# A change to a kernel

A Trainium2 kernel in raw Bass. Each change is traced through the code before it is run; then its result is given, and at the end why.

## The inputs

From the reference program:

~~~python
kernel_name = 'mk_xattn_seq_d4_seqx_r8_687a22'
~~~

The reference program's inputs, by name, type and shape:

~~~text
x: float32 [4, 256, 256]
ctx_2048: float32 [4, 64, 256]
mask_BxS2_ik0: int32 [4, 64]
mask_BxS2_bf1: bool [4, 64]
L0_xattn_q_w: float32 [256, 256]
L0_xattn_q_b: float32 [256]
L0_xattn_kv_w: float32 [256, 512]
L0_xattn_kv_b: float32 [512]
L0_xattn_out_w: float32 [256, 256]
L0_xattn_out_b: float32 [256]
L0_xattn_postnorm_w: float32 [256]
L0_xattn_mlp_w1: float32 [256, 1024]
L0_xattn_mlp_b1: float32 [1024]
L0_xattn_mlp_w2: float32 [1024, 256]
L0_xattn_mlp_b2: float32 [256]
L1_xattn_ln1_scale: float32 [256]
L1_xattn_ln1_offset: float32 [256]
L1_xattn_wq1: float32 [256, 2048]
L1_xattn_bq1: float32 [2048]
L1_xattn_wk1: float32 [256, 2048]
L1_xattn_bk1: float32 [2048]
L1_xattn_wv1: float32 [256, 2048]
L1_xattn_bv1: float32 [2048]
L1_xattn_wo1: float32 [2048, 256]
L1_xattn_bo1: float32 [256]
L1_xattn_bias_k1: float32 [1, 1, 16, 128]
L1_xattn_bias_v1: float32 [1, 1, 16, 128]
L1_xattn_ln2_scale: float32 [256]
L1_xattn_ln2_offset: float32 [256]
L1_xattn_wq2: float32 [256, 2048]
L1_xattn_bq2: float32 [2048]
L1_xattn_wk2: float32 [256, 2048]
L1_xattn_bk2: float32 [2048]
L1_xattn_wv2: float32 [256, 2048]
L1_xattn_bv2: float32 [2048]
L1_xattn_wo2: float32 [2048, 256]
L1_xattn_bo2: float32 [256]
L1_xattn_bias_k2: float32 [1, 1, 16, 128]
L1_xattn_bias_v2: float32 [1, 1, 16, 128]
L1_xattn_ln_mlp_scale: float32 [256]
L1_xattn_ln_mlp_offset: float32 [256]
L1_xattn_w_fc1: float32 [256, 1024]
L1_xattn_b_fc1: float32 [1024]
L1_xattn_w_fc2: float32 [1024, 256]
L1_xattn_b_fc2: float32 [256]
L2_xattn_ln1_w: float32 [256]
L2_xattn_ln1_b: float32 [256]
L2_xattn_q_w: float32 [256, 256]
L2_xattn_q_b: float32 [256]
L2_xattn_k_w: float32 [256, 256]
L2_xattn_k_b: float32 [256]
L2_xattn_v_w: float32 [256, 256]
L2_xattn_v_b: float32 [256]
L2_xattn_cproj_w: float32 [256, 256]
L2_xattn_cproj_b: float32 [256]
L2_xattn_ln2_w: float32 [256]
L2_xattn_ln2_b: float32 [256]
L2_xattn_fc_w: float32 [256, 1024]
L2_xattn_fc_b: float32 [1024]
L2_xattn_proj_w: float32 [1024, 256]
L2_xattn_proj_b: float32 [256]
L3_xattn_ln1_scale: float32 [256]
L3_xattn_ln1_offset: float32 [256]
L3_xattn_wq1: float32 [256, 2048]
L3_xattn_bq1: float32 [2048]
L3_xattn_wk1: float32 [256, 2048]
L3_xattn_bk1: float32 [2048]
L3_xattn_wv1: float32 [256, 2048]
L3_xattn_bv1: float32 [2048]
L3_xattn_wo1: float32 [2048, 256]
L3_xattn_bo1: float32 [256]
L3_xattn_bias_k1: float32 [1, 1, 16, 128]
L3_xattn_bias_v1: float32 [1, 1, 16, 128]
L3_xattn_ln2_scale: float32 [256]
L3_xattn_ln2_offset: float32 [256]
L3_xattn_wq2: float32 [256, 2048]
L3_xattn_bq2: float32 [2048]
L3_xattn_wk2: float32 [256, 2048]
L3_xattn_bk2: float32 [2048]
L3_xattn_wv2: float32 [256, 2048]
L3_xattn_bv2: float32 [2048]
L3_xattn_wo2: float32 [2048, 256]
L3_xattn_bo2: float32 [256]
L3_xattn_bias_k2: float32 [1, 1, 16, 128]
L3_xattn_bias_v2: float32 [1, 1, 16, 128]
L3_xattn_ln_mlp_scale: float32 [256]
L3_xattn_ln_mlp_offset: float32 [256]
L3_xattn_w_fc1: float32 [256, 1024]
L3_xattn_b_fc1: float32 [1024]
L3_xattn_w_fc2: float32 [1024, 256]
L3_xattn_b_fc2: float32 [256]
~~~

## The kernel

This version passes the check below. Parts that the changes do not touch are left out, as marked.

~~~python
import numpy as np
from contextlib import ExitStack
import concourse.bass as bass
from concourse import mybir
F32 = mybir.dt.float32
F32R = mybir.dt.float32r
I32 = mybir.dt.int32
U8 = mybir.dt.uint8
ACT = mybir.ActivationFunctionType
ALU = mybir.AluOpType
AX = mybir.AxisListType
P = 128
D = 256
DH = D // P
B = 4
S = 256
C = 64
TOK = B * S
TILES = TOK // P
H = 16
# ... lines 21 to 26 left out
VO = HD + 1
# ... lines 28 to 33 left out
COLS = {}
def _col(name, n):
    COLS[name] = (sum(w for _, w in COLS.values()), n)
for _v in ("bk", "bv", "bias_k", "bias_v"):
    for _l, _i in ATTN:
        _col(f"{_l}_{_v}{_i}", H)
# ... lines 40 to 57 left out
NCOLS = sum(w for _, w in COLS.values())
# ... lines 59 to 75 left out
def build(nc, t):
    ctx = ExitStack()
    with ctx:
        def sb(name, shape, dt=F32):
            return ctx.enter_context(nc.sbuf_tensor(name, shape, dt))
        def sem(name):
            return ctx.enter_context(nc.semaphore(name))
        x = sb("x", [P, TILES, D])
        ctxT = sb("ctxT", [P, 2, DH, B * C])
        cols = sb("cols", [P, NCOLS])
        brow = sb("brow", [P, len(ROWS), D])
        ident = sb("ident", [P, P])
        ones = sb("ones", [P, P])
# ... lines 89 to 103 left out
        kinT = arena[:, 2048:4608].rearrange("p (d b n) -> p d b n", d=DH, b=B)
        w0 = arena[:, 4608:5632].rearrange("p (w d n) -> p w d n", w=2, d=DH)
# ... lines 106 to 130 left out
        Q0 = first_q[:, :].rearrange("p (m j e n) -> p m j e n", m=2, j=4, e=2)
# ... lines 132 to 155 left out
        def pT0(n):
            k = n % 8
            if k < 4:
                return early_slots[:, k, :]
            if k == 4:
                return arena[:, 1024:1024 + VT0 * P]
            at = 2 * 4 * KEYS0 + (k - 5) * VT0 * P
            return late_slots[:, at:at + VT0 * P]
        mx = sb("mx", [P, 2, H])
        mx2 = sb("mx2", [P, 2, H])
        sm = sb("sm", [P, 2, H])
        rinv = sb("rinv", [P, 2, H])
        nb = sb("nb", [P, 2, 2])
        qT2 = arena[:, 4096:5120].rearrange("p (k m n) -> p k m n", k=2, m=4)
        on = arena[:, 5120:5632].rearrange("p (k n) -> p k n", k=2)
        oT = sb("oT", [P, 2, DH, P])
        hid = arena[:, 0:4096].rearrange("p (k f n) -> p k f n", k=2, f=FT)
        hidL = arena_r[:, 0:4096].rearrange("p (k f n) -> p k f n", k=2, f=FT)
        hidH = arena_r[:, 5632:9728].rearrange("p (k f n) -> p k f n", k=2, f=FT)
        ps = ctx.enter_context(nc.psum_tensor("ps", [P, 8, 512], F32))
        spare_k = nc.dram_tensor("spare_k", (B, 2, 2, P, KEYS0), F32).ap()
        spare_q = nc.dram_tensor("spare_q", (B, 2, 2, P, S), F32).ap()
        in_vec = sem("in_vec")
        in_vw0 = sem("in_vw0")
# ... lines 180 to 185 stand in the diff
        in_l2 = sem("in_l2")
        in_ring = [sem(f"in_ring{i}") for i in range(RING)]
        stored = sem("stored")
        pool_set = sem("pool_set")
        consts_ready = sem("consts_ready")
        mask_ready = sem("mask_ready")
        kvd_ready = sem("kvd_ready")
        xb_ready = sem("xb_ready")
        proj_ps = sem("proj_ps")
        proj_act = sem("proj_act")
        proj_dve = sem("proj_dve")
        s0_ps = sem("s0_ps")
# ... lines 198 to 203 stand in the diff
        row_set = sem("row_set")
        w0_scaled = sem("w0_scaled")
        base_ps = sem("base_ps")
        base_copied = sem("base_copied")
        hl_ready = sem("hl_ready")
        v0_ps = sem("v0_ps")
        v0_ready = sem("v0_ready")
        pv0_ps = sem("pv0_ps")
        o0_ready = sem("o0_ready")
        rinv0_ready = sem("rinv0_ready")
        w0_pool = sem("w0_pool")
        t0_ps = sem("t0_ps")
        pt0_ready = sem("pt0_ready")
        kv_ps = sem("kv_ps")
        k_ready = sem("k_ready")
        k_rest = sem("k_rest")
        v_ready = sem("v_ready")
        g_ready = sem("g_ready")
        u_ready = sem("u_ready")
        wq_ready = sem("wq_ready")
        vpart_ready = sem("vpart_ready")
        vacc_ready = sem("vacc_ready")
# ... lines 226 to 271 left out
        def col(name, i=0, n=1):
            at = COLS[name][0] + i
            return cols[:, at:at + n]
        PASSES = ((0, 0), (0, 1), (1, 0))
        HALF = H // 2 * C
        def up_slot(l, b, f):
            if b == 0 and l > 0:
                bank, half = (((2, 4, 5, 6) if l == 2 else (0, 1, 2, 5))[f // 2], f % 2)
            else:
                bank, half = f // 2, f % 2
            return ps[:, bank, half * 256:(half + 1) * 256]
        TURN_M = ((7, 7), (7, 7), (4, 2), (7, 7))
        SCORES = ((0, 1), (2, 5))
        def turn_bank(l, b):
            return TURN_M[l][b] if b < 2 else 4
        JOBS = [("kc", m) for m in range(4)] + [("vc", b) for b in range(B)]
        NJ = len(JOBS)
        def step0(n):
            return n // 16, 4 * (n // 8 % 2) + n % 4, n // 4 % 2
        def base0_out(t):
            bank = 7 - t if t < 4 else 7
            return ps[:, bank, 0:S] if t % 2 else ps[:, bank, 0:KEYS0]
        def v0_out(b, j):
            if j < 2:
                return ps[:, 7 if b else 3, 256 * j:256 * j + 256]
# ... lines 297 to 311 stand in the diff
                sp.dma_start(w1[:, :, :], t["w1"][l]).then_inc(in_w1, 16)
                sp.dma_start(w2[:, :, :], t["w2"][l]).then_inc(in_w2, 16)
            def load_keys(a):
                if a >= 2:
                    sp.wait_ge(wq_ready, (a - 1) * H)
                sp.dma_start(lnb[:, a % 2, :, 0:D], t["lnb"][a]).then_inc(in_ln, 16)
                for h in range(H):
                    n = a * H + h
                    if n >= RING:
                        sp.wait_ge(vw_ps, n - RING + 1)
                        sp.wait_ge(vpart_ready, n - RING + 1)
                    sp.dma_start(ring[:, n % RING, :], t["heads"][a, h]).then_inc(in_ring[n % RING], 16)
            def spread0(b, m):
                q = 2 * b + m
# ... lines 326 to 332 stand in the diff
                    sp.wait_ge(mask_ready, 1)
                    sp.wait_ge(row_set, 32)
                sp.dma_start(K0[96:97, m, :, 0:C].bitcast(F32),
                             mask0[96:97, b * C:(b + 1) * C].bitcast(F32).unsqueeze(1).broadcast_to([1, 4, C]))\
                    .then_inc(in_k0[m], 16)
                sp.wait_ge(hl_out[0], 16 * (q + 1))
# ... lines 339 to 351 stand in the diff
            sp.wait_ge(pool_set, 1)
# ... lines 353 to 359 stand in the diff
            sp.dma_start(x[:, :, :], t["x"]).then_inc(in_w0, 16)
            sp.dma_start(brow[:, :, :], t["brow"]).then_inc(in_w0, 16)
            load_mlp(0)
            for b in range(1, B):
                spread0(b, 0)
                spread0(b, 1)
            sp.wait_ge(s0_ps, TILES * PAIRS)
            load_keys(0)
            load_mlp(1)
            load_keys(1)
            sp.wait_ge(vw_ps, 2 * H)
            sp.wait_ge(vpart_ready, 2 * H)
            sp.dma_start(wp2, t["wp2"]).then_inc(in_l2, 16)
            sp.dma_start(vw2, t["vw2"]).then_inc(in_l2, 16)
            sp.wait_ge(rows_done, rows_before("M1"))
            sp.dma_start(ctxD, t["ctxD"]).then_inc(in_l2, 16)
            load_mlp(2)
            sp.wait_ge(rows_done, rows_before("M2"))
            load_keys(2)
            load_mlp(3)
            load_keys(3)
            for b in range(B):
                sp.wait_ge(rows_done, rows_before("M3") + b + 1)
                sp.dma_start(t["out"][b], x[:, 2 * b:2 * b + 2, :]).then_inc(stored, 16)
            sp.wait_ge(stored, 16 * B)
        @block.gpsimd
        def _(pool):
            g = nc.gpsimd
            g.memset(ones[:, :], 1.0).then_inc(pool_set, 1)
            g.memset(V0, 0.0).then_inc(pool_set, 1)
            g.memset(ident[:, :], 0.0).then_inc(pool_set, 1)
            g.memset(e16q[:, :], 0.0).then_inc(pool_set, 1)
            pool.wait_ge(pool_set, 4)
            g.affine_select(out=ident[:, :], in_=ident[:, :], compare_op=ALU.not_equal, fill=1.0,
                            base=0, pattern=[[-1, P]], channel_multiplier=1).then_inc(pool_set, 1)
            g.memset(e16q[:, :].rearrange("p (q r) -> p q r", q=4)[:, :, HD:HD + 1], 1.0).then_inc(pool_set, 1)
            g.memset(lnb[:, :, 1, D:D + 1], 1.0).then_inc(pool_set, 1)
            pool.wait_ge(pool_set, 7)
# ... lines 398 to 422 left out
            def split_weights(l, j):
                c, high = j // 2, j % 2 == 0
                part = slice(c % 2 * 512, c % 2 * 512 + 512)
                two = slice(2 * (c - 4), 2 * (c - 4) + 2)
                w = w1[:, c // 2, part] if c < 4 else w2[:, two, :]
                wH = w1H[:, c // 2, part] if c < 4 else w2H[:, two, :]
                wL = w1L[:, c // 2, part] if c < 4 else w2L[:, two, :]
# ... lines 430 to 443 left out
            for n in range(TILES * PAIRS):
                pool.wait_ge(rinv0_ready, n + 1)
                w = prob0[:, n % 4, :].rearrange("p (e c) -> p e c", e=2)
                g.tensor_tensor(w, w, rinv[:, n % 2, 0:2].unsqueeze(2).broadcast_to([P, 2, KEYS0]), ALU.mult)\
# ... lines 448 to 459 left out
            def tokens(a):
                for n in range(TILES):
# ... lines 462 to 470 left out
                    g.tensor_tensor(pm, pm, rinv[:, k, 0:H // 2].unsqueeze(2).broadcast_to([P, H // 2, C]), ALU.mult)\
# ... lines 472 to 535 left out
        @block.tensor
        def _(pe):
            mm = nc.tensor.matmul
            def project():
                for n, (kind, i) in enumerate(JOBS):
# ... lines 541 to 543 left out
                    if kind == "kc":
                        for d in range(DH):
                            mm(o[:, 0:B * C], wp2[:, d, 512 + i * P:512 + (i + 1) * P], ctxT[:, 0, d, :],
                               start=(d == 0), stop=False)
                        mm(o[:, 0:B * C], e16q[:, :], mask2[:, :], start=False, stop=True).then_inc(proj_ps, 1)
                    else:
                        for d in range(DH):
                            m = mm(o[:, 0:D], ctxD[:, d, i, :], vw2[:, 0, d, :], start=(d == 0), stop=(d == 1))
                        m.then_inc(proj_ps, 1)
            def turn_m(l, b):
# ... lines 554 to 557 left out
                for d in range(DH):
                    for u in range(2):
                        at = d * 256 + u * P
                        last = nc.tensor.transpose(ps[:, turn_bank(l, b), at:at + P],
                                                   z[:, k, u, d * P:(d + 1) * P], ident[:, :])
                last.then_inc(zmT_ps, 1)
            def up(l, b, fs):
# ... lines 565 to 569 left out
                for f in fs:
                    if b >= 1 and f % 2 == 0:
                        pe.wait_ge(hid_ready, (n - 1) * FT + f + 2)
                    block = slice(f * P, (f + 1) * P)
                    o = up_slot(l, b, f)
                    for d in range(DH):
                        mm(o, w1H[:, d, block], hH[:, k, d, :], start=(d == 0), stop=False)
                        mm(o, w1H[:, d, block], hL[:, k, d, :], start=False, stop=False)
                        last = mm(o, w1L[:, d, block], hH[:, k, d, :], start=False, stop=(d == 1))
                    last.then_inc(f1_ps, 1)
                    if f == FT // 2 - 1 and 1 <= b < B - 1:
                        turn_m(l, b + 1)
            def down(l, b):
                n, k = l * B + b, b % 2
                if b == 0:
                    pe.wait_ge(w_split, 8 * l + 8)
                else:
                    pe.wait_ge(rows_done, rows_before(f"M{l}") + b)
                for u in range(2):
                    at = slice(u * P, (u + 1) * P)
                    for f in range(FT):
                        if u == 0 and f % 2 == 0:
                            pe.wait_ge(hidL_ready, (n * FT + f) // 2 + 1)
                        o = ps[:, 5 + u, 0:D]
                        mm(o, hidH[:, k, f, at], w2H[:, f, :], start=(f == 0), stop=False)
                        mm(o, hidH[:, k, f, at], w2L[:, f, :], start=False, stop=False)
                        last = mm(o, hidL[:, 1 - k, f, at], w2H[:, f, :], start=False, stop=(f == FT - 1))
                last.then_inc(f2_ps, 1)
            def attend0():
                N = TILES * PAIRS
                def base(t):
# ... lines 601 to 606 stand in the diff
                    last.then_inc(base_ps, 1)
                def values_of(b, j):
                    o = v0_out(b, j)
                    if j < 2:
                        for v in range(2):
                            for d in range(DH):
                                at = C * j + v * P
                                last = mm(o[:, v * P:(v + 1) * P], kinT[:, d, b, at:at + P], vw0[:, d, :, j, :],
                                          start=(d == 0), stop=(d == 1))
                    else:
                        for d in range(DH):
                            mm(o[0:C, 0:P], kinT[:, d, b, S:KEYS0], vw0[:, d, :, 0, :], start=(d == 0), stop=(d == 1))
                            last = mm(o[C:P, 0:P], kinT[:, d, b, 0:C], vw0[:, d, :, 1, :], start=(d == 0), stop=(d == 1))
                    last.then_inc(v0_ps, 1)
                def scores(n):
                    b, r, u = step0(n)
                    m, j = r // 4, r % 4
                    if n == 0:
                        pe.wait_ge(row_set, 32)
                    if n % 8 == 0:
                        pe.wait_ge(in_k0[m], 64 * (b + 1))
                        pe.wait_ge(in_q0[m], 96 * (b + 1))
# ... lines 629 to 632 left out
                    for e in range(2):
                        last = mm(ps[:, 2 * (n % 2) + e, 0:KEYS0], Q0[0:97, m, j, e, u * P:(u + 1) * P],
                                  K0[0:97, m, j, :], start=True, stop=True)
                    last.then_inc(s0_ps, 1)
                def turn(n):
                    pe.wait_ge(w0_pool, n + 1)
                    if n == 0:
                        pe.wait_ge(hl_ready, 4)
# ... lines 641 to 646 left out
                def values(n):
                    pe.wait_ge(pt0_ready, n + 4)
                    if n % 16 == 0:
                        pe.wait_ge(v0_ready, 3 * (n // 16) + 3)
                    if n % 8 == 0 and n > 0:
                        pe.wait_ge(o0_ready, n // 8)
                    for c in range(VT0):
                        for i in range(n, n + 4):
                            b, r, u = step0(i)
                            at = slice(32 * (r % 4), 32 * (r % 4) + 32)
                            last = mm(ps[at, 6, u * P:(u + 1) * P], V0[:, b, c, r, :], pT0(i)[:, c * P:(c + 1) * P],
                                      start=(c == 0), stop=(c == VT0 - 1))
                    last.then_inc(pv0_ps, 1)
                def output(g):
                    if g == 0:
                        pe.wait_ge(in_w0, 16 * 4)
                    pe.wait_ge(o0_ready, 2 * (g // 2 + 1))
                    bank = 6 if g == TILES - 2 else 7
                    for d in range(DH):
                        last = mm(ps[:, bank, 256:512], oT0[:, g // 2 % 2, g % 2, d, :], ow0[:, d, :],
                                  start=(d == 0), stop=(d == 1))
                    last.then_inc(o_ps, 1)
# ... lines 669 to 679 stand in the diff
                        if more:
                            pe.wait_ge(hl_ready, t + 2)
                        output(2 * (b - 1))
                    elif step == 6 and b >= 1:
                        pe.wait_ge(rows_done, 2 * (b - 1) + 1)
                        output(2 * (b - 1) + 1)
                    elif step == 8 and more:
                        if b >= 1:
                            pe.wait_ge(rows_done, 2 * b)
                        else:
                            pe.wait_ge(hl_ready, t + 2)
                        base(t + 2)
                    elif step == 10 and more:
                        pe.wait_ge(hl_ready, t + 3)
                        base(t + 3)
                    elif step == 12 and more:
                        pe.wait_ge(hl_ready, t + 4)
                        values_of(b + 1, 0)
                        values_of(b + 1, 1)
                    elif step == 14 and more:
                        pe.wait_ge(v0_ready, 3 * (b + 1) + 2)
                        values_of(b + 1, 2)
                for t in range(4):
                    base(t)
                pe.wait_ge(in_vw0, 16)
# ... lines 705 to 710 stand in the diff
                    if 3 <= i < N + 3:
                        turn(i - 3)
                    if i >= 7 and i % 4 == 3:
                        values(i - 7)
                    if i < N:
                        aside(i % 16, i // 16)
                    if i == N - 1:
                        turn_m(0, 0)
                    elif i == N:
                        pe.wait_ge(p0_ready, N - 1)
                        up(0, 0, range(0, 4))
                    elif i == N + 1:
                        pe.wait_ge(p0_ready, N)
                        turn_m(0, 1)
                        up(0, 0, range(4, FT))
                output(TILES - 2)
                pe.wait_ge(hm_ready, 2)
                output(TILES - 1)
            def heads_kv(a, h):
                n = a * H + h
                k, w = n % 2, ring[:, n % RING, :]
                pe.wait_ge(in_ring[n % RING], 16 * (n // RING + 1))
# ... lines 733 to 735 left out
                for d in range(DH):
                    mm(ps[:, k, 0:B * C], w[:, d * P:(d + 1) * P], ctxT[:, 0, d, :], start=(d == 0), stop=(d == 1))
                for d in range(DH):
                    last = mm(ps[:, k, 256:512], w[:, 256 + d * P:256 + (d + 1) * P], ctxT[:, h % 2, d, :],
                              start=(d == 0), stop=(d == 1))
                last.then_inc(kv_ps, 1)
            def turn_z(tile, n):
                k, at = tile % 2, 256 if tile == 1 else 0
# ... lines 744 to 746 left out
                for d in range(DH):
                    last = nc.tensor.transpose(ps[:, 7, at + d * P:at + (d + 1) * P],
                                               z[:, k, 0, d * P:(d + 1) * P], ident[:, :])
                last.then_inc(zT_ps, 1)
            def keys(a, seq):
                l, i = ATTN[a]
                def products(h):
# ... lines 754 to 759 left out
                    for d in range(DH):
                        for p, (c, e) in enumerate(PASSES):
                            last = mm(ps[:, 2 + k, d * B * C:(d + 1) * B * C], wq[:, k, c, d * P:(d + 1) * P], KT[:, k, e, :],
# ... lines 763 to 770 left out
                    for g in range(2):
                        last = mm(ps[:, 4 + k, g * D:(g + 1) * D], VT[:, k, g * P:(g + 1) * P],
# ... lines 773 to 781 left out
            def tokens(a, seq):
                base = seq * TILES
                pe.wait_ge(a_act, H * (a + 1))
                def constant_row():
                    pe.wait_ge(vacc_ready, H * (a + 1))
                    mm(ps[:, 6, 0:D], ones[:, :], vacc[:, :], start=True, stop=False)
                    mm(ps[:, 6, 0:D], ones[0:1, :], bo[:, a, :], start=False, stop=True).then_inc(crow_ps, 1)
                def scores(g):
# ... lines 790 to 794 left out
                    elif g >= 2:
                        pe.wait_ge(s_used, n - 1)
                    sl = slice(2 * (b % 2), 2 * (b % 2) + 2)
                    for half in range(2):
                        cols_of = slice(4 * half, 4 * half + 4)
                        for d in range(DH):
                            last = mm(ps[:, SCORES[k][half], :], hT[:, k, d, 0:P],
# ... lines 802 to 814 left out
                def output(g):
# ... lines 816 to 821 left out
                    for c in range(PAIRS):
                        last = mm(ps[:, 6, 0:D], pT[:, k, c, :], VW[:, b, c, :], start=(c == 0), stop=(c == PAIRS - 1))
# ... lines 824 to 828 left out
                for i in range(1, TILES + 1):
# ... lines 830 to 838 left out
                    elif a % 2 == 1:
# ... lines 840 to 854 left out
            def attend2(seq):
# ... lines 856 to 861 left out
                def queries(g):
# ... lines 863 to 865 left out
                    for m in range(4):
                        for d in range(DH):
                            last = mm(ps[:, 4, m * P:(m + 1) * P], wp2[:, d, m * P:(m + 1) * P], hT[:, g % 2, d, 0:P],
                                      start=(d == 0), stop=(d == 1))
                    last.then_inc(q_ps, 1)
                def scores(g):
                    k, b = g % 2, g // 2
                    pe.wait_ge(q_ready, g + 1)
                    for m in range(4):
                        last = mm(ps[:, m, 0:4 * C], qT2[:, k, m, :], KC[:, m, b, :], start=True, stop=True)
# ... lines 876 to 884 left out
                def values(g):
                    n, k, b = base + g, g % 2, g // 2
                    pe.wait_ge(pT_act, n + 1)
                    for r in range(PAIRS):
                        at = 256 + r % 4 * 2 * VO
                        last = mm(ps[:, r // 4, at:at + 2 * VO], pT[:, k, r, :],
                                  VC[:, b, r, :, :].rearrange("p e c -> p (e c)"), start=True, stop=True)
                    last.then_inc(pv_ps, 1)
                def output(g):
                    pe.wait_ge(oT_ready, g + 1)
                    for d in range(DH):
                        last = mm(ps[:, 3, 256:512], oT[:, g % 2, d, :], vw2[:, 1, d, :], start=(d == 0), stop=(d == 1))
# ... lines 897 to 917 left out
                for i in range(TILES + 3):
# ... lines 919 to 935 left out
                        turn_m(2, 0)
                    elif i == TILES + 1:
                        pe.wait_ge(hid_ready, 2 * B * FT + 2)
                        turn_m(2, 1)
                        up(2, 0, range(4, FT))
                    if i < TILES + 2:
                        turns(i + 2, i - 2)
                    if i == TILES:
                        up(2, 0, range(0, 4))
            def mlp(l):
                base = l * B
                for i in range(1, B + 1):
                    if i == 1 and l == 2:
                        up(l, i, range(0, 6))
                        pe.wait_ge(rows_done, rows_before(f"M{l}"))
                        up(l, i, range(6, FT))
                    elif i < B:
                        up(l, i, range(FT))
                    elif l % 2 == 0:
                        pe.wait_ge(hid_ready, (base + B - 1) * FT + 4)
                        heads_kv(l, 0)
                        heads_kv(l, 1)
# ... lines 958 to 963 stand in the diff
            keys(0, 0)
            tokens(0, 0)
            keys(1, 1)
            tokens(1, 1)
            mlp(1)
            attend2(2)
            mlp(2)
            keys(2, 3)
            tokens(2, 3)
            keys(3, 4)
            tokens(3, 4)
            mlp(3)
        def job_out(eng, copy, n):
            kind, i = JOBS[n]
            o = ps[:, n % 7, :]
            if kind == "kc":
                c = COLS["L2_k_b"][0] + i
                for j in range(4):
                    at = slice(32 * j, 32 * j + 32)
                    last = copy(KC[at, i, :, j * C:(j + 1) * C], o[at, 0:B * C].rearrange("p (b n) -> p b n", b=B),
                                cols[at, c:c + 1])
                return last
            ov = o[:, 0:D].rearrange("p (r e c) -> p r e c", r=PAIRS, e=2)
            copy(VC[0:C, i, :, 0, 0:HD], ov[0:C, :, 0, :], None)
            return copy(VC[C:P, i, :, 1, 0:HD], ov[C:P, :, 1, :], None)
        @block.scalar
        def _(act):
            a_ = nc.scalar.activation
            def copy(out, in_, bias):
                if bias is None:
                    return a_(out, in_, ACT.Copy)
                return a_(out, in_, ACT.Identity, bias=bias)
            act.wait_ge(pool_set, 1)
            a_(mx2[:, 0, 0:1], ones[:, 0:1], ACT.Exp)
            act.wait_ge(in_vec, 64)
            def base0(t):
                m, w = t // 2 % 2, t % 2
# ... lines 1001 to 1007 stand in the diff
                   bias=qb0[:, m:m + 1] if w else col("L0_k_b", m)).then_inc(base_copied, 1)
            def values_of0(b, j):
                act.wait_ge(v0_ps, 3 * b + max(j, 1) + 1)
                o = v0_out(b, j)
                if j < 2:
                    last = a_(V0[:, b, 3 * j:3 * j + 2, :, HD * j:HD * j + HD],
                              o.rearrange("p (t r c) -> p t r c", t=2, r=PAIRS), ACT.Copy)
                else:
                    a_(V0[0:C, b, 2, :, 0:HD], o[0:C, 0:P].rearrange("p (r c) -> p r c", r=PAIRS), ACT.Copy)
                    last = a_(V0[C:P, b, 2, :, HD:2 * HD], o[C:P, 0:P].rearrange("p (r c) -> p r c", r=PAIRS), ACT.Copy)
                last.then_inc(v0_ready, 1)
            def exp0(n):
                act.wait_ge(nb_ready, n + 1)
                if n >= 2:
                    act.wait_ge(rinv0_ready, n - 1)
                if n >= 4:
                    act.wait_ge(t0_ps, n - 3)
                for e in range(2):
                    last = a_(prob0[:, n % 4, e * KEYS0:(e + 1) * KEYS0], ps[:, 2 * (n % 2) + e, 0:KEYS0], ACT.Exp,
                              bias=nb[:, n % 2, e:e + 1], scale=-1.0, accum_out=sm[:, n % 2, e:e + 1])
                last.then_inc(p0_ready, 1)
            def values0(half):
# ... lines 1030 to 1035 left out
            def turned_o(n, bias, at):
                k = n % 2
                act.wait_ge(oT_ps, n + 1)
                for d in range(DH):
                    last = a_(oT[:, k, d, :], ps[:, 7, at + d * P:at + (d + 1) * P], ACT.Identity, bias=col(bias, d))
                last.then_inc(oT_ready, 1)
            MLP = (("L0_postnorm_w", "zero", "L0_mlp_b1", ACT.Gelu_apprx_tanh),
                   ("L1_ln_mlp_scale", "L1_ln_mlp_offset", "L1_b_fc1", ACT.Gelu),
                   ("L2_ln2_w", "L2_ln2_b", "L2_fc_b", ACT.Gelu_apprx_tanh),
                   ("L3_ln_mlp_scale", "L3_ln_mlp_offset", "L3_b_fc1", ACT.Gelu))
            def turned_m(l, b):
                n, k = l * B + b, b % 2
                scale, offset, _, _ = MLP[l]
                act.wait_ge(zmT_ps, n + 1)
                for dst in (hT, hH):
                    for d in range(DH):
                        last = a_(dst[:, k, d, :], ps[:, turn_bank(l, b), d * 256:(d + 1) * 256], ACT.Identity,
                                  scale=col(scale, d), bias=col(offset, d))
                last.then_inc(hm_ready, 1)
            def gelus(l, b, fs):
                n = l * B + b
                _, _, bias, gelu = MLP[l]
                for f in fs:
                    if f % 2 == 0:
                        act.wait_ge(f1_ps, n * FT + f + 2)
                    a_(hidH[:, b % 2, f, :], up_slot(l, b, f), gelu, bias=col(bias, f))
                    a_(hid[:, (b + 1) % 2, f, :], up_slot(l, b, f), gelu, bias=col(bias, f)).then_inc(hid_ready, 1)
                    if f == FT // 2 - 1 and 1 <= b < B - 1:
                        turned_m(l, b + 1)
# ... lines 1065 to 1079 stand in the diff
                        values_of0(b + 1, 1)
                    elif step == 14:
                        values_of0(b + 1, 2)
                if i == N - 1:
                    turned_m(0, 0)
                elif i == N + 1:
                    gelus(0, 0, range(0, 4))
                    turned_m(0, 1)
                elif i == N + 2:
                    gelus(0, 0, range(4, FT))
                if i >= 11 and i % 8 == 3:
                    values0(i // 8 - 1)
            def plus_one(n):
                at = 256 if n % TILES == 1 else 0
                act.wait_ge(zT_ps, n + (2 if n % TILES == 0 else 1))
                a_(hT[:, n % 2, :, 0:P], ps[:, 7, at:at + D].rearrange("p (d n) -> p d n", d=DH), ACT.Identity,
                   bias=ones[:, 0:1]).then_inc(h_ready, 1)
            def scaled(n, scale, offset, bank=7):
                k = n % 2
                act.wait_ge(zT_ps, n + 1)
                for d in range(DH):
                    last = a_(hT[:, k, d, 0:P], ps[:, bank, d * P:(d + 1) * P], ACT.Identity,
                              scale=col(scale, d), bias=col(offset, d))
# ... lines 1103 to 1108 left out
            def keys(a, seq):
# ... lines 1110 to 1112 left out
                for step in range(H + 1):
                    n = a * H + step
                    k = n % 2
                    if step < H:
# ... lines 1117 to 1125 left out
                        a_(vpart[:, k, :], ring[:, n % RING, WO:WO + D], ACT.Copy, scale=col(f"{l}_bias_v{i}", step))\
                            .then_inc(vpart_ready, 1)
                    if step >= 1:
                        n, h = n - 1, step - 1
# ... lines 1130 to 1137 left out
                    if step == 1:
# ... lines 1139 to 1170 left out
            def attend2(seq):
# ... lines 1172 to 1178 left out
                for i in range(TILES + 2):
# ... lines 1180 to 1199 left out
                    elif i == TILES:
# ... lines 1201 to 1204 left out
            keys(0, 0)
            tokens(0, 0)
            keys(1, 1)
            tokens(1, 1)
            mlp(1)
            attend2(2)
            mlp(2)
            keys(2, 3)
            tokens(2, 3)
            keys(3, 4)
            tokens(3, 4)
            mlp(3)
        @block.vector
        def _(dve):
            v = nc.vector
            steps = [0]
            def link(ins):
                steps[0] += 1
                ins.then_inc(dve_step, 1)
                dve.wait_ge(dve_step, steps[0])
            def copy(out, in_, bias):
                if bias is None:
# ... lines 1227 to 1233 stand in the diff
            at_k, at_bias = COLS["L1_bk1"][0], COLS["L1_bias_k1"][0]
            v.tensor_tensor(kvd[:, :, :].rearrange("p w n -> p (w n)"), cols[:, at_k:at_k + 8 * H],
                            cols[:, at_bias:at_bias + 8 * H], ALU.subtract).then_inc(kvd_ready, 1)
            link(v.tensor_copy(mask_f[:, :], mask_i[:, :]))
            v.tensor_scalar(mask0[:, :], mask_f[:, :], 0.0, -MASKED, ALU.is_equal, ALU.mult)
            link(v.tensor_copy(mask2[:, :], mask_u[:, :]))
            v.tensor_scalar(mask2[:, :], mask2[:, :], 0.0, MASKED, ALU.is_equal, ALU.mult).then_inc(mask_ready, 1)
            def split0(t):
                m, w = t // 2 % 2, t % 2
                at = slice(KEYS0, KEYS0 + S) if w else slice(0, KEYS0)
                dve.wait_ge(base_copied, t + 1)
# ... lines 1245 to 1251 stand in the diff
                if n >= 2:
                    dve.wait_ge(p0_ready, n - 1)
                j = 2 * (n % 2)
                v.tensor_reduce(nb[:, n % 2, :], ps[:, j:j + 2, 0:KEYS0], AX.X, ALU.min).then_inc(nb_ready, 1)
            def copy0(n):
                dve.wait_ge(t0_ps, n + 1)
                if n >= 8:
                    dve.wait_ge(pv0_ps, (n - 8) // 4 + 1)
                v.tensor_copy(pT0(n), ps[:, 4:6, :].rearrange("p q n -> p (q n)")[:, 0:VT0 * P]).then_inc(pt0_ready, 1)
            def invert0(n):
                k = n % 2
                dve.wait_ge(p0_ready, n + 1)
                if n >= 2:
                    dve.wait_ge(w0_pool, n - 1)
                v.reciprocal(rinv[:, k, 0:2], sm[:, k, 0:2]).then_inc(rinv0_ready, 1)
            def rows0(g):
                dve.wait_ge(o_ps, g + 1)
                dve.wait_ge(xb_ready, g + 1)
                bank = 6 if g == TILES - 2 else 7
                v.tensor_tensor(x0[:, g, :], ps[:, bank, 256:512], x0[:, g, :], ALU.add).then_inc(rows_done, 1)
            def spread(src, k, u, rms):
                if rms:
# ... lines 1274 to 1285 left out
                    last = spread(src[:, 2 * b + u, :], b % 2, u, rms)
                last.then_inc(var_ready, 1)
            def mlp_z(l, b):
                src, rms = (x0, True) if l == 0 else (x, False)
                k = b % 2
                if b >= 2:
                    dve.wait_ge(zmT_ps, l * B + b - 1)
                elif l >= 1:
                    dve.wait_ge(zT_ps, (1, 2, 4)[l - 1] * TILES + TILES - 1 + b)
                dve.wait_ge(rstd_ready, norms_before(f"M{l}") + b + 1)
                for u in range(2):
                    last = normalise(z[:, k, u, :], src[:, 2 * b + u, :], k, u, rms)
                last.then_inc(zm_ready, 1)
            def mlp_split(l, b):
                dve.wait_ge(hm_ready, l * B + b + 1)
                v.tensor_tensor(hL[:, b % 2, :, :], hT[:, b % 2, :, :], hH[:, b % 2, :, :].bitcast(F32), ALU.subtract)\
                    .then_inc(hs_ready, 1)
            N = TILES * PAIRS
            for i in range(N + 3):
                step, b = i % 16, i // 16
                if step in (5, 7) and 1 <= b < B:
                    rows0(2 * (b - 1) + (0 if step == 5 else 1))
                if i < N:
# ... lines 1309 to 1315 stand in the diff
                if i == 50:
                    dve.wait_ge(rows_done, 2)
                    mlp_spread(0, 0)
                elif i == 52:
                    dve.wait_ge(rows_done, 4)
                    mlp_spread(0, 1)
                elif i in (56, 58):
                    mlp_z(0, (i - 56) // 2)
                elif i == N:
                    mlp_split(0, 0)
            def weights(a, h):
                l, i = ATTN[a]
                n = a * H + h
                k = n % 2
                dve.wait_ge(in_ring[n % RING], 16 * (n // RING + 1))
                if h == 0:
                    dve.wait_ge(g_ready, a + 1)
                link(v.tensor_tensor_reduce(sq[:, :], ring[:, n % RING, 2 * D:WO], lnb[:, a % 2, 1, :], 1.0 / D, 0.0,
                                            ALU.mult, ALU.add, rho[:, k:k + 1]))
                dve.wait_ge(u_ready, n + 1)
                if n >= 2:
                    dve.wait_ge(a_ps, n - 1)
                link(v.tensor_scalar(wq[:, k, 0, :], u[:, k, :], rho[:, k:k + 1], None, ALU.add))
# ... lines 1339 to 1404 left out
            def tokens(a, seq):
                base = seq * TILES
                def softmax(g):
# ... lines 1408 to 1411 left out
                    part = [slice(0, H // 2), slice(H // 2, H)]
                    def of(stats, half):
                        return stats[:, k, part[half]].unsqueeze(2).broadcast_to([P, H // 2, C])
                    for half in range(2):
# ... lines 1416 to 1419 left out
                        link(v.tensor_reduce(mx[:, k, part[half]], main[half], AX.X, ALU.max))
# ... lines 1421 to 1429 left out
                    v.tensor_reduce(sm[:, k, part[0]], pm[0], AX.X, ALU.add)
                    dve.wait_ge(e_ready, n + 1)
                    link(v.tensor_reduce(sm[:, k, part[1]], pm[1], AX.X, ALU.add))
# ... lines 1433 to 1440 left out
                for g in range(TILES):
# ... lines 1442 to 1448 left out
                    elif a % 2 == 1 and g == TILES - 2:
# ... lines 1450 to 1452 left out
                    elif a % 2 == 1 and g == TILES - 1:
# ... lines 1454 to 1463 left out
            def attend2(seq):
# ... lines 1465 to 1470 left out
                def queries(g):
                    dve.wait_ge(q_ps, g + 1)
                    v.tensor_tensor(qT2[:, g % 2, :, :], ps[:, 4, :].rearrange("p (m n) -> p m n", m=4),
                                    col("L2_q_b", 0, 4).unsqueeze(2).broadcast_to([P, 4, P]), ALU.add)\
                        .then_inc(q_ready, 1)
                def values(g):
# ... lines 1477 to 1481 left out
                    v.tensor_tensor(on[:, k, :].rearrange("p (q h c) -> p q h c", q=2, h=PAIRS), o[:, :, :, 0:HD],
                                    rk.unsqueeze(3).broadcast_to([P, 2, PAIRS, HD]), ALU.mult).then_inc(on_ready, 1)
                tile_z("L2", base + 2, 2)
                queries(0)
                for i in range(TILES + 3):
# ... lines 1487 to 1490 left out
                    if i < TILES:
# ... lines 1492 to 1496 left out
                        v.tensor_tensor(pm, main, mj.unsqueeze(3).broadcast_to([P, 4, 4, C]), ALU.subtract)\
# ... lines 1498 to 1514 left out
                    elif i == TILES - 2:
# ... lines 1516 to 1518 left out
                    elif i == TILES - 1:
# ... lines 1520 to 1547 left out
def _layout(i):
    i = {k.replace("_xattn_", "_"): np.asarray(v) for k, v in i.items()}
# ... lines 1550 to 1553 left out
    kinT = _halves(np.ascontiguousarray(kin.reshape(B * KEYS0, D).T)).reshape(P, DH, B, KEYS0)
# ... lines 1555 to 1557 left out
    cols = np.zeros((P, NCOLS), f)
    for name, (at, n) in COLS.items():
# ... lines 1560 to 1563 left out
        elif name == "L0_v_b":
            v = kvb[:, 1].reshape(n, P).T
        elif name == "L2_q_b":
            v = _padded_bias(i[name], 1.0)
        elif name == "L2_k_b":
# ... lines 1569 to 1571 left out
        cols[:, at:at + n] = v
    brow = np.stack([i[r] for r in ROWS])
    heads = np.zeros((4, H, P, WIDTH), f)
    for a, (l, k) in enumerate(ATTN):
# ... lines 1576 to 1581 left out
    return {
        "ctxT": np.stack([_halves(cT), _halves(cTs)], axis=1),
        "ctxD": _halves(cD).reshape(P, DH, B, 2 * C),
        "kinT": kinT,
        "x": np.ascontiguousarray(i["x"].reshape(TILES, P, D).transpose(1, 0, 2)),
        "cols": cols,
# ... lines 1588 to 1590 left out
        "w0": np.stack([_halves(np.ascontiguousarray(kvw[:, :, 0])), _halves(i["L0_q_w"])], axis=1),
# ... lines 1592 to 1601 left out
def kernel(**inputs):
# ... lines 1603 to 1610 left out
    t["mask_i"] = t["mask_i"].broadcast_to([P, B * C])
    t["brow"] = t["brow"].unsqueeze(0).broadcast_to([P, len(ROWS), D])
    t["lnb"] = [t["lnb"][a].unsqueeze(0).broadcast_to([P, 2, D]) for a in range(4)]
# ... lines 1614 to 1618 left out
~~~

## The check

Each version is built for the chip and then run in the instruction-level simulator with its race detector on. The run must end, and the outputs must be finite and agree with the reference within bounds. A version can fail by a data race, a semaphore race, a deadlock, NaN or inf, wrong values, a read of memory that it has not written, or a refusal by the build. The simulator fills memory that was never written with NaN and refuses most reads of bytes that still belong to an earlier tile.

## Change 1, to the kernel above

~~~diff
--- before.py
+++ after.py
@@ -180,6 +180,7 @@
         in_kin = sem("in_kin")
         in_w0 = sem("in_w0")
         in_base = sem("in_base")
+        in_w0q = sem("in_w0q")
         in_w1 = sem("in_w1")
         in_w2 = sem("in_w2")
         in_ln = sem("in_ln")
@@ -198,6 +199,7 @@
         nb_ready = sem("nb_ready")
         p0_ready = sem("p0_ready")
         hl_out = [sem(f"hl_out{i}") for i in range(2)]
+        q_out = sem("q_out")
         in_k0 = [sem(f"in_k0_{i}") for i in range(2)]
         in_q0 = [sem(f"in_q0_{i}") for i in range(2)]
         q0_set = sem("q0_set")
@@ -297,15 +299,24 @@
             return ps[:, 7 if b else 2, 0:P]
         block = ctx.enter_context(nc.Block())
         SEQ = (0, 1, 3, 4)
+        def spread_q(eng, b, m):
+            for block, part in enumerate((0, 0, 1)):
+                for e in range(2):
+                    at = 32 * block + 16 * e
+                    eng.dma_start(Q0[at:at + 16, m, :, e, :].bitcast(F32),
+                                  spare_q[b, m, part].rearrange("(j e q) n -> e q j n", j=4, e=2)[e])\
+                        .then_inc(in_q0[m], 16)
         @block.sync
         def _(sp):
-            sp.dma_start(w0, t["w0"]).then_inc(in_base, 16)
+            sp.dma_start(w0[:, 0, :, :], t["w0"][:, 0, :, :]).then_inc(in_base, 16)
             sp.dma_start(kinT[:, :, 0, :], t["kinT"][:, :, 0, :]).then_inc(in_base, 16)
+            sp.dma_start(w0[:, 1, :, :], t["w0"][:, 1, :, :]).then_inc(in_w0q, 16)
             sp.dma_start(cols[:, :], t["cols"]).then_inc(in_vec, 16)
             sp.dma_start(mask_i[:, :], t["mask_i"]).then_inc(in_vec, 16)
             sp.dma_start(mask_u[:, :], t["mask_u"]).then_inc(in_vec, 16)
             sp.dma_start(bo[:, :, :], t["bo"]).then_inc(in_vec, 16)
             sp.dma_start(arena[:, 10752:11264].rearrange("p (d n) -> p d n", d=DH), t["vw0"]).then_inc(in_vw0, 16)
+            sp.dma_start(kinT[:, :, 1, :], t["kinT"][:, :, 1, :]).then_inc(in_kin, 16)
             def load_mlp(l):
                 if l > 0:
                     sp.wait_ge(rows_done, rows_before(f"M{l - 1}") + B)
@@ -326,7 +337,7 @@
                 for w, (spare, at) in enumerate(((spare_k, slice(0, KEYS0)), (spare_q, slice(KEYS0, KEYS0 + S)))):
                     sp.wait_ge(hl_ready, 2 * q + w + 1)
                     sp.dma_start(spare[b, m].rearrange("c p n -> p c n"), HL[:, m, :, at].bitcast(F32))\
-                        .then_inc(hl_out[w], 16)
+                        .then_inc(q_out if q == 0 and w == 1 else hl_out[w], 16)
                 if b >= 1:
                     sp.wait_ge(s0_ps, 16 * (b - 1) + 8 * m + 8)
                 if q == 0:
@@ -339,13 +350,9 @@
                 for block, part in enumerate((0, 1, 0)):
                     sp.dma_start(K0[32 * block:32 * block + 32, m, :, :].bitcast(F32),
                                  spare_k[b, m, part].rearrange("(j q) n -> q j n", j=4)).then_inc(in_k0[m], 16)
-                sp.wait_ge(hl_out[1], 16 * (q + 1))
-                for block, part in enumerate((0, 0, 1)):
-                    for e in range(2):
-                        at = 32 * block + 16 * e
-                        sp.dma_start(Q0[at:at + 16, m, :, e, :].bitcast(F32),
-                                     spare_q[b, m, part].rearrange("(j e q) n -> e q j n", j=4, e=2)[e])\
-                            .then_inc(in_q0[m], 16)
+                if q > 0:
+                    sp.wait_ge(hl_out[1], 16 * q)
+                    spread_q(sp, b, m)
             sp.wait_ge(q0_set, 1)
             sp.dma_start(K0[96:97, :, :, :].bitcast(F32).rearrange("p m j n -> p (m j n)"),
                          first_q[0:1, 0:2 * 4 * KEYS0].bitcast(F32)).then_inc(row_set, 16)
@@ -353,7 +360,7 @@
             sp.dma_start(first_q[96:97, :].bitcast(F32).rearrange("p (k n) -> p k n", n=P),
                          ones[96:97, :].unsqueeze(1).broadcast_to([1, 32, P])).then_inc(row_set, 16)
             spread0(0, 0)
-            sp.dma_start(kinT[:, :, 1:B, :], t["kinT"][:, :, 1:B, :]).then_inc(in_kin, 16)
+            sp.dma_start(kinT[:, :, 2:B, :], t["kinT"][:, :, 2:B, :]).then_inc(in_kin, 16)
             spread0(0, 1)
             sp.dma_start(ctxT[:, :, :, :], t["ctxT"]).then_inc(in_w0, 16)
             sp.dma_start(ow0, t["ow0"]).then_inc(in_w0, 16)
@@ -601,6 +608,8 @@
                     b, m, w = t // 4, t // 2 % 2, t % 2
                     if t == 1:
                         pe.wait_ge(w0_scaled, 1)
+                    if t == 4 or t == 8:
+                        pe.wait_ge(in_kin, 4 * t)
                     for d in range(DH):
                         last = mm(base0_out(t), w0[:, w, d, m * P:(m + 1) * P], kinT[:, d, b, C * w:KEYS0],
                                   start=(d == 0), stop=(d == 1))
@@ -669,11 +678,10 @@
                 def aside(step, b):
                     more = b + 1 < B
                     t = 4 * (b + 1)
-                    if step == 0 and more:
-                        pe.wait_ge(in_kin, 16)
+                    if step == 0 and more and b >= 1:
                         pe.wait_ge(v0_ready, 3 * b + 3)
                         base(t)
-                    elif step == 2 and more:
+                    elif step == 2 and more and b >= 1:
                         pe.wait_ge(hl_ready, t + 1)
                         base(t + 1)
                     elif step == 4 and b >= 1:
@@ -705,6 +713,11 @@
                 for j in range(3):
                     values_of(0, j)
                 pe.wait_ge(consts_ready, 1)
+                pe.wait_ge(hl_ready, 4)
+                base(4)
+                pe.wait_ge(hl_ready, 5)
+                base(5)
+                keep_warm(8, D)
                 for i in range(N + 4):
                     if i < N:
                         scores(i)
@@ -958,6 +971,12 @@
                     if i == 1:
                         pe.wait_ge(rows_done, rows_before(f"M{l}"))
                     down(l, i - 1)
+            def keep_warm(n, cols):
+                for _ in range(n):
+                    mm(ps[:, 6, 0:cols], ones[:, :], ones[:, :].unsqueeze(1).broadcast_to([P, cols // P, P]),
+                       start=True, stop=True)
+            pe.wait_ge(pool_set, 1)
+            keep_warm(9, P)
             pe.wait_ge(in_base, 32)
             attend0()
             mlp(0)
@@ -1001,7 +1020,8 @@
                 b, at = t // 4, slice(KEYS0, KEYS0 + S) if w else slice(0, KEYS0)
                 act.wait_ge(base_ps, t + 1)
                 if b >= 1:
-                    act.wait_ge(hl_out[w], 16 * (2 * (b - 1) + m + 1))
+                    if w == 0 or t > 5:
+                        act.wait_ge(hl_out[w], 16 * (2 * (b - 1) + m + 1 - w))
                 if t == 1:
                     act.wait_ge(w0_scaled, 2)
                 a_(HL[:, m, 0, at], base0_out(t), ACT.Identity,
@@ -1065,15 +1085,20 @@
             N = TILES * PAIRS
             for t in range(4):
                 base0(t)
+            act.wait_ge(q0_set, 1)
+            act.wait_ge(q_out, 16)
+            spread_q(act, 0, 0)
             act.wait_ge(consts_ready, 1)
             for j in range(3):
                 values_of0(0, j)
+            base0(4)
+            base0(5)
             for i in range(N + 4):
                 step, b = i % 16, i // 16
                 if i < N:
                     exp0(i)
                 if b + 1 < B:
-                    if step in (0, 2, 8, 10):
+                    if step in (8, 10) or (b >= 1 and step in (0, 2)):
                         base0(4 * (b + 1) + (0, 2, 8, 10).index(step))
                     elif step == 12:
                         values_of0(b + 1, 0)
@@ -1227,7 +1252,7 @@
                     return v.tensor_copy(out, in_)
                 return v.tensor_scalar(out, in_, bias, None, ALU.add)
             v.memset(Q0[0:96, :, :, :, :].bitcast(F32), 0.0).then_inc(q0_set, 1)
-            dve.wait_ge(in_base, 32)
+            dve.wait_ge(in_w0q, 16)
             v.tensor_scalar(w0[:, 1, :, :], w0[:, 1, :, :], -1.0 / HD, None, ALU.mult).then_inc(w0_scaled, 1)
             dve.wait_ge(in_vec, 64)
             v.tensor_scalar(qb0[:, :], col("L0_q_b", 0, DH), -1.0 / HD, None, ALU.mult).then_inc(w0_scaled, 1)
@@ -1245,7 +1270,7 @@
                 v.scalar_tensor_tensor(HL[:, m, 1, at], base0_out(t),
                                        qb0[:, m:m + 1] if w else col("L0_k_b", m), HL[:, m, 0, at].bitcast(F32),
                                        ALU.add, ALU.subtract).then_inc(hl_ready, 1)
-            for t in range(4):
+            for t in range(6):
                 split0(t)
             def max0(n):
                 dve.wait_ge(s0_ps, n + 1)
@@ -1309,7 +1334,7 @@
                     max0(i)
                 if 1 <= i <= N:
                     invert0(i - 1)
-                if step in (1, 3, 9, 11) and b + 1 < B:
+                if b + 1 < B and (step in (9, 11) or (b >= 1 and step in (1, 3))):
                     split0(4 * (b + 1) + (1, 3, 9, 11).index(step))
                 if i >= 3:
                     copy0(i - 3)
~~~

### Trace

**Step 1. The diff, hunk by hunk.**
- New semaphores `in_w0q` and `q_out`.
- `spread_q(eng, b, m)`: six DMAs into `Q0`, each +16 on `in_q0[m]`.
- The `w0` load is split (half 0 on `in_base`, half 1 on `in_w0q`), and `kinT` batch 1 loads early on `in_kin`.
- The `spare_q` dump for q = 0 now signals `q_out`, not `hl_out[1]`.
- SP spreads Q only for q > 0, with the wait `16 * q`.
- The later `kinT` load covers batches 2 and 3, also on `in_kin`.
- `base(t)` waits on `in_kin` at t = 4 and t = 8. `aside` skips steps 0 and 2 for b = 0.
- PE runs `base(4)`, `base(5)` and `keep_warm(8, D)` before the score loop, and `keep_warm(9, P)` at the start, both into bank 6.
- ACT's `base0` wait is renumbered. ACT issues `spread_q(act, 0, 0)` and runs `base0(4)` and `base0(5)` early.
- DVE waits on `in_w0q`, runs six early splits, and skips those at steps 1 and 3 of b = 0.

**Step 2. Split of `w0`.** `base(0)` reads `w0[:, 0]` and `kinT` batch 0, and PE waits `in_base` 32, which is both of its DMAs. DVE scales `w0[:, 1]` after `in_w0q` 16, its only DMA. `base(1)` waits `w0_scaled` 1. Every byte read has a matching wait.

**Step 3. `keep_warm`.** It is defined before `attend0()` is called, so the closure resolves. It reads `ones`, whose memset is the first pool instruction, after `pool_set` 1. The moving operand is [P, 1, P] or [P, 2, P], with 128 or 256 output columns, inside one bank. A three-dimensional moving operand with a flat output is already used by `vw0[:, d, :, j, :]`. The first call precedes `base(1)`, which also uses bank 6, on the same engine. Could the second call overwrite `base(1)` before it is read? `pe.wait_ge(hl_ready, 4)` means splits 0 to 3 are done, and each followed its ACT copy. Nothing else uses bank 6 until `values`, which restarts its groups with `start=True`.

**Step 4. `base(4)` and `base(5)`.** Both use bank 7. `base(0)` left bank 7 by `hl_ready` 4, and `base(5)` waits `hl_ready` 5. The dropped `v0_ready` wait concerned banks 3 and 2 for b = 0, which these do not touch. `base(6)` at step 8 waits `hl_ready` 6, which DVE's sixth split supplies. ACT and DVE produce t = 4 and 5 exactly once each: their steps 0, 2 and 1, 3 are skipped for b = 0.

**Step 5. `HL` reuse.** `base0(4)` waits `hl_out[0]` 16, the q = 0 key dump. `base0(5)` skips the wait, but ACT has already passed `act.wait_ge(q_out, 16)`, so the q = 0 query dump has finished reading. `base0(7)` waits `hl_out[1]` at 16*(0+1+1-1) = 16, the q = 1 dump, now first on that semaphore. `base0(9)` waits 32, the q = 2 dump. SP's wait `16 * q` gives 16 at q = 1 and 112 at q = 7. The numbering agrees.

**Step 6. Deadlock?** ACT blocks on `q_out` after `base0(3)`. SP issues that dump at `hl_ready` 2, which needs only t = 0 and 1. PE's early bases need ACT to go on, and ACT needs nothing from PE's scores there. SP waits on `mask_ready`, which DVE signals before its splits. No cycle appears.

**Step 7. Order of ACT's Q spread.** `spread_q(act, 0, 0)` writes `Q0[0:16, 0, :, 0, :]` first, so it writes partition 0. Who else touches partition 0 of `Q0`? `Q0` is a view of `first_q`. SP's row setup uses `first_q[0:1, 0:2 * 4 * KEYS0]` as the source of `K0[96:97]`. With 256 columns per (m, j, e), Q0's m = 0 half is columns 0 to 2047, and the DMA's range starts at 0 and covers 8 * `KEYS0` columns. The two overlap in partition 0.

In the old code SP passed `sp.wait_ge(row_set, 32)` inside `spread0(0, 0)` before its own Q spread, so the read of zeros had finished. ACT waits only `q0_set` 1 and `q_out` 16. Does `q_out` imply `row_set`? In `spread0` the dump loop comes first, and the `row_set` wait comes after it. The `q_out` DMA is therefore issued with the row DMA possibly still open.

**Step 8. Is there another path that closes it?** `hl_ready` comes from PE, ACT and DVE work on t = 0 and 1. None of that waits on `row_set`; the only other printed wait on it is PE's, at score n = 0. Both DMAs were issued by SP, but the Trainium skill's DMA page says completion is not FIFO per issuing engine and that the completion semaphore is what orders DMAs. The `q_out` dump has no data dependence on the row DMA. So the read of `first_q` partition 0 and ACT's write are unordered. In practice the row DMA starts early, so values may come out right, but nothing printed orders the pair.

**Step 9. `in_kin`.** It now has two DMAs: batch 1 early, then batches 2 and 3 after `spread0(0, 0)`. PE's wait at t = 4 is for 16. Does anything make the first complete before the second is issued? SP's waits in between are on `pool_set`, `q0_set`, `hl_ready`, `mask_ready`, `row_set` and `hl_out[0]`, none of which follows from batch 1's arrival. The Trainium skill warns that two DMAs in flight on one semaphore can meet such a wait early. This is a second weakness, of the semaphore kind. The wait for 32 at t = 8 covers both DMAs.

**Step 10. `in_q0` across issuers.** ACT's six DMAs give 96 on `in_q0[0]`. The next ones, for b = 1, come from SP after `s0_ps` 8, and scores 0 to 7 followed PE's wait for 96. That closes.

**Step 11. Weighing.** Two unordered places remain: ACT's write of `Q0` partition 0 against the row setup's read, and the shared `in_kin`. The first appears when ACT issues its first spread after `q_out`; the second needs the later `kinT` increments, which SP issues only after `hl_out[0]` and a run of DMAs. The `Q0` conflict is likely to be met first. A detector that took one queue's DMAs as completing in order would clear both. The forecast is a data race on `first_q`/`Q0`.

Verdict before the run: it fails with a data race (chance of passing: 24 in 100).

### Result

The version passed the check. It also gave the right result on a Trainium2 chip.

## Why change 1 passed

A near version failed with a semaphore race:

~~~text
SemaphoreRace: SP (I-80) increments semaphore 127:hl_out1 from 16 to 32 and is not ordered after Activation (I-7217)'s wait for it >= 16, which can be met by SP (I-68) (incremented it to 16) and also by this update: on hardware the wait may pass after either.
~~~

From that version to this one:

~~~diff
--- before.py
+++ after.py
@@ -200,4 +200,5 @@
         p0_ready = sem("p0_ready")
         hl_out = [sem(f"hl_out{i}") for i in range(2)]
+        q_out = sem("q_out")
         in_k0 = [sem(f"in_k0_{i}") for i in range(2)]
         in_q0 = [sem(f"in_q0_{i}") for i in range(2)]
@@ -337,5 +338,5 @@
                     sp.wait_ge(hl_ready, 2 * q + w + 1)
                     sp.dma_start(spare[b, m].rearrange("c p n -> p c n"), HL[:, m, :, at].bitcast(F32))\
-                        .then_inc(hl_out[w], 16)
+                        .then_inc(q_out if q == 0 and w == 1 else hl_out[w], 16)
                 if b >= 1:
                     sp.wait_ge(s0_ps, 16 * (b - 1) + 8 * m + 8)
@@ -351,5 +352,5 @@
                                  spare_k[b, m, part].rearrange("(j q) n -> q j n", j=4)).then_inc(in_k0[m], 16)
                 if q > 0:
-                    sp.wait_ge(hl_out[1], 16 * (q + 1))
+                    sp.wait_ge(hl_out[1], 16 * q)
                     spread_q(sp, b, m)
             sp.wait_ge(q0_set, 1)
@@ -1020,5 +1021,6 @@
                 act.wait_ge(base_ps, t + 1)
                 if b >= 1:
-                    act.wait_ge(hl_out[w], 16 * (2 * (b - 1) + m + 1))
+                    if w == 0 or t > 5:
+                        act.wait_ge(hl_out[w], 16 * (2 * (b - 1) + m + 1 - w))
                 if t == 1:
                     act.wait_ge(w0_scaled, 2)
@@ -1085,5 +1087,5 @@
                 base0(t)
             act.wait_ge(q0_set, 1)
-            act.wait_ge(hl_out[1], 16)
+            act.wait_ge(q_out, 16)
             spread_q(act, 0, 0)
             act.wait_ge(consts_ready, 1)
~~~

The riskiest new access is ACT's `spread_q(act, 0, 0)`. It overwrites partition 0 of `Q0`, which SP's row setup reads as `first_q[0:1, 0:2 * 4 * KEYS0]`. The line that keeps it right is `act.wait_ge(q_out, 16)`. The `q_out` dump is issued on SP after both row DMAs, and its slowest dim is 128 partitions, so by the Trainium skill's DMA page it runs on all 16 engines. Each engine's increment lands only after its earlier writes, and earlier descriptors of that queue have then finished reading.

In the near version the same wait was on `hl_out[1]`. The message says Activation's wait for 16 could be met by I-68 and also by I-80, likely the q = 0 and q = 1 query dumps. With SP's q = 0 wait gone, SP waited neither on I-68 nor on any DMA that it issued after I-68 before issuing I-80, so part-counts of both could add up to 16. Giving the q = 0 dump `q_out` leaves one increment on it. The renumbered waits then match: SP waits for `16 * q`, 16 at q = 1, before the q = 2 dump. The rule comes from the message and that page; that the checker orders one queue this way is inferred.

The trace in hindsight. Step 7 is right that the row DMA may still be open when the `q_out` dump is issued. Step 8 went wrong: it took "completion is not FIFO per issuing engine" from the page and stopped there. The page's example is a later k = 1 DMA after an earlier k = 16 one; here the later DMA is the wide one. Counting k from `spare[b, m].rearrange("c p n -> p c n")` gives 16, so a full `q_out` covers the row DMAs.

Step 9 is false for the same reason. It said none of SP's waits follows from batch 1's arrival. Before the second `in_kin` load is issued, `sp.wait_ge(hl_out[0], 16 * (q + 1))` passes at 16, and that dump is also 128 partitions wide and was issued after batch 1. So batch 1 has landed before the second increment can begin, and PE's wait for 16 can be met only by the first. Step 11 counted these two as unordered and built the forecast on the first, so it falls with them. The passing version has neither fault.

Step 5's renumbering holds on recount: 16 at t = 4, 16 at t = 7, 32 at t = 9. It did not ask why `q_out` needed to be separate.

To carry over. When a wait on a later DMA is asked to cover an earlier DMA of the same issuing queue (SP's or ACT's), count the engines of the later one: a full count from a 16-engine DMA covers earlier ones, while a narrower DMA says nothing about the engines it does not use. When a wait between two increments of one semaphore is removed, check that the later increment is still ordered after the earlier one, or after the wait that counts only the earlier one.
